# A change to a kernel

A Trainium2 kernel in raw Bass. Each change is traced through the code before it is run; then its result is given, and at the end why.

## The inputs

From the reference program:

~~~python
kernel_name = 'mk_flamingo_gated_d2_seqx_r8_3b70f5'
~~~

The reference program's inputs, by name, type and shape:

~~~text
x: float32 [32, 128, 128]
ctx_1024: float32 [32, 128, 128]
g_xattn: float32 [2]
g_ffn: float32 [2]
L0_xattn_ifgate_w: float32 [16, 384]
L0_xattn_ifgate_b: float32 [16]
L0_xattn_outnorm_w: float32 [128]
L0_ffn_W1: float32 [512, 128]
L0_ffn_b1: float32 [512]
L0_ffn_W2: float32 [128, 512]
L0_ffn_b2: float32 [128]
L1_ffn_gate_weight: float32 [8, 128]
L1_ffn_w1: float32 [8, 512, 128]
L1_ffn_b1: float32 [8, 512]
L1_ffn_w2: float32 [8, 128, 512]
L1_ffn_b2: float32 [8, 128]
~~~

## The kernel

This version passes the check below. Parts that the changes do not touch are left out, as marked.

~~~python
import math
from contextlib import ExitStack
import concourse.bass as bass
import concourse.mybir as mybir
F32 = mybir.dt.float32
BF16 = mybir.dt.bfloat16
I16 = mybir.dt.int16
I32 = mybir.dt.int32
U32 = mybir.dt.uint32
ALU = mybir.AluOpType
ACT = mybir.ActivationFunctionType
AX = mybir.AxisListType.X
P = 128
B = 32
# ... lines 15 to 19 left out
G4 = B // 4
# ... lines 21 to 53 left out
def program(nc, x, ctx_, g_x, g_f, if_w, if_b, on_w, a_w1, a_b1, a_w2, a_b2, gate_w, m_w1, m_b1, m_w2, m_b2, out):
    with ExitStack() as stack:
# ... lines 56 to 99 left out
        dsq = Bm[:, 0:4096].rearrange("p (b j) -> p b j", b=B)
# ... lines 101 to 125 left out
        identb = sb("identb", [P, P], BF16)
# ... lines 127 to 134 left out
        pidx = sb("pidx", [P, 8], I32)
        hidx = sb("hidx", [P, 8], I32)
        hidf = sb("hidf", [P, 8])
        pm = sb("pm", [P, 16])
        hneg = sb("hneg", [P, 8])
        hpos = sb("hpos", [P, 8])
        cst = sb("cst", [P, 8])
        bns = sb("bns", [P, B, 6])
        lnt = sb("lnt", [P, 8, B])
        ifw_n = Bm[0:16, 8704:9088]
        ifb_b = sb("ifb_b", [P, 16])
        onw_b = sb("onw_b", [P, D])
        tgr = sb("tgr", [P, 4])
        tg = sb("tg", [P, 4])
        ab1_n = Bm[0:NC, 9088:9216]
        ab2_b = sb("ab2_b", [P, D])
        gw_n = Bm[0:E, 9216:9344]
        mb1_n = Bm[0:E * NC, 9344:9472]
        b2blk = sb("b2blk", [96, 4, D])
        small_t = sb("small_t", [P, 92])
        gw = Bm[:, 6528:6592].rearrange("p (n w) -> p n w", n=2)
        sums = Bm[:, 6656:7680].rearrange("p (n t) -> p n t", n=2)
        pre = slab[:, 0:512].rearrange("p (b w) -> p b w", b=B)
        nlf = slab[:, 512:768].rearrange("p (b h) -> p b h", b=B)
        a_tok = slab[:, 768:1024].rearrange("p (b h) -> p b h", b=B)
        ncs = slab[:, 1024:1280].rearrange("p (b h) -> p b h", b=B)
        expnm = sb("expnm", [P, B, NH])
        fin = slab[:, 1280:2048].rearrange("p (k m) -> p k m", k=3)
        mm = sb("mm", [P, 24])
        gwarm = mm[:, 23:24]
        gq = sb("gq", [2, 8])
        qs = sb("qs", [P, 40])
        w1n = Bm[:, 12800:13312]
        w2n = Bm[:, 13312:13824]
        wtmp = Bm[:, 13824:14848]
        wqb = xn_w1[:, 3584:4096].bitcast(BF16)
        w1q = slab2[:, 0:256].bitcast(BF16)
        w2q = slab2[:, 256:512].bitcast(BF16).rearrange("p (c d) -> p c d", c=NC)
        aa = sb("aa", [P, B])
        ee = sb("ee", [2 * B, HALF + 1])
        pathm = Bm[:, 4096:8192].rearrange("p (b j) -> p b j", b=B)
        hmm = sb("hmm", [P, 2, B])
# ... lines 177 to 182 stand in the diff
        wraw = slab[:, 0:2048].rearrange("p (s c) -> p s c", s=4)
        lg = A[:, 15360:15616].rearrange("p (b e) -> p b e", b=B)
        gts = A[:, 15616:15872].rearrange("p (b e) -> p b e", b=B)
        gparts = A[:, 0:384].bitcast(BF16).rearrange("p (g w) -> p g w", g=G4)
        gpT = A[0:96, 384:896].bitcast(BF16)
        b2parts = A[0:96, 896:1152].bitcast(BF16)
        sel = sb("sel", [P, 16])
        seli = sb("seli", [P, 16], U32)
        key, ones32, step = (seli[:, k:k + 1] for k in range(3))
        cand, digit, base = seli[:, 4:7], seli[:, 8:11], seli[:, 12:15]
        ykept = Bm[:, 0:NS * 4096]
        gbias = Bm[:, NS * 4096:(NS + 1) * 4096]
        S = {n: sem(n) for n in (
            "pool_step", "dve_step", "act_step",
            "consts_made", "mask_swapped", "small_in", "b2_in", "small_turned", "small_kept", "tg_ready",
            "csq_done", "aa_turned", "bn_done", "ln_sqrt", "ln_done", "shift_ready", "ln_half", "q_turned", "c_turned", "q_kept", "k_kept",
            "gates_summed", "gates_kept", "gates_turned", "gates_biased", "gates_capped", "nlf_ready", "cumsum_done", "a_ready", "a_turned",
            "m_ready", "m_turned", "m_tok_ready", "expnm_ready", "av_ready", "cut_done", "left_over", "part_ready", "mblk_ready", "vaug_ready",
            "out_cleared", "ld_ready", "sc_ready", "exp_done", "prod_done", "av_done", "ot_kept", "o_turned", "o_kept",
            "gain_ready", "norm_step", "onto_step", "osq_done", "osum_done", "root_step", "roots_ready", "weighted", "x2_ready",
# ... lines 203 to 209 stand in the diff
            "x4_scales", "x4_even", "x4_odd", "x4_turned", "x4_kept", "x4_split", "logits_done", "count_ready", "count_all", "late_added", "bias_added", "gb_kept",
            "b2_split", "gl_ready", "gt_turned", "gt_kept", "gb_done", "h_ready", "h_gelu", "h_low_pool", "h_low_dve", "y_ready",
            "y_added", "stored")}
        x_in = [sem(f"x_in{c}") for c in range(4)]
        ctx_in = [sem(f"ctx_in{c}") for c in range(4)]
        raw_in = [sem(f"raw_in{c}") for c in range(4)]
        rows_in = x_in + ctx_in[:1]
        def bank(n, a=0, b=512):
            return PS[:, n, a:b]
        def bankb(n):
            return PS[:, n, 0:256].bitcast(BF16)
        bias_bank_b = PS[:, 6, :].bitcast(BF16)
        def expansion_bank(g):
            return 2 + g if g in (2, 3) else 6 + g % 2
        def turned_bank(g):
            return 7 - g % 2 if g else 6
        def rows_of(j, left=False):
            if j:
                return res_late if left else av_late
            return (av_res if left else av)[:, :, 0:4]
        def flat(v, w):
            return v[:, w].rearrange("p g t -> p (g t)")
        def side(v, j):
            return v[:, :, 4 * j:4 * j + 4]
        def g4(ap, g):
            return ap[:, 4 * g:4 * g + 4]
        def four(ap):
            return ap.rearrange("p (k t) -> p k t", k=4)
        def rep(ap, n):
            return ap.unsqueeze(1).to_broadcast([ap.shape[0], n, ap.shape[1]])
        def kept(m):
            return oall[:, 4 * (m % 4):4 * (m % 4) + 4, :].rearrange("p b (s w) -> p (b s) w", s=2)
        def heads(m):
            return kept(m).rearrange("p n (j w) -> p n j w", j=4)
        def by_head(ap):
            return ap.rearrange("p (n j w) -> p n j w", j=4, w=DH)
        def spread_out(f):
            return f.rearrange("p (n j) -> p n j", j=4).unsqueeze(3).to_broadcast([P, 8, 4, DH])
        def last(ap, n):
            return ap.unsqueeze(2).to_broadcast([ap.shape[0], ap.shape[1], n])
        def raw_load(sp, n):
            if n >= 4:
                sp.wait_ge(S["raw_turned"], n - 3)
            if n < E:
                dst, src = four(wraw[:, n % 4, :]), m_w1[n].rearrange("(c p) d -> p c d", c=NC)
# ... lines 255 to 261 left out
        def _(sp):
# ... lines 263 to 283 left out
            for g in range(G4):
                if g == G4 - 1:
                    sp.wait_ge(S["rows_stored"], 16 * 2 * (G4 - 2))
# ... lines 287 to 289 left out
                for c in range(2):
                    sp.wait_ge(S["rooted_done"], 2 * g + c + 1)
                    sp.dma_start(rows_dram[:, c, 4 * g:4 * g + 4], rooted[HALF * c:HALF * c + HALF, 4 * g:4 * g + 4]).then_inc(
                        S["rows_stored"] if g < G4 - 2 else S["late_stored"], 16)
# ... lines 294 to 296 left out
            sp.wait_ge(S["late_stored"], 16 * 2 * 2)
# ... lines 298 to 312 left out
        def _(pool):
            steps = [0]
            def link(ins):
                steps[0] += 1
                ins.then_inc(S["pool_step"], 1)
                pool.wait_ge(S["pool_step"], steps[0])
            pool.memset(identf[:], 0.0)
            pool.memset(identb[:], 0.0)
# ... lines 321 to 330 left out
            pool.affine_select(out=identb[:], in_=identb[:], compare_op=ALU.not_equal, fill=1.0, base=0, pattern=line, channel_multiplier=-1)
# ... lines 332 to 339 left out
            pool.tensor_scalar(identn[:], identb[:], -1.0, 0.0, ALU.mult, ALU.add)
# ... lines 341 to 347 left out
                ins.then_inc(S["onto_step"], 1)
                pool.wait_ge(S["onto_step"], m * 6 + i)
            def normed(m):
                pool.wait_ge(S["roots_ready"], m + 1)
                f = lambda k: fin[:, k, 32 * m:32 * m + 32]
                t = osq[:, m % 2]
                chain(pool.tensor_tensor(f(2), f(0), f(0), ALU.mult), m, 1)
                chain(pool.tensor_tensor(f(2), f(2), f(1), ALU.mult), m, 2)
                chain(pool.tensor_scalar(f(2), f(2), -0.5, 1.5, ALU.mult, ALU.add), m, 3)
                chain(pool.tensor_tensor(f(0), f(0), f(2), ALU.mult), m, 4)
                chain(pool.tensor_tensor(by_head(t), heads(m)[:, :, :, 0:DH], spread_out(f(0)), ALU.mult), m, 5)
                chain(pool.tensor_tensor(four(t), four(t), rep(onw_b[:], 4), ALU.mult), m, 6)
            def onto(m):
                pool.tensor_tensor(g4(xs, m), g4(xs, m), four(osq[:, m % 2]), ALU.add).then_inc(S["x2_ready"], 1)
            for m in range(G4 - 1):
                normed(m)
                onto(m)
            m = G4 - 1
            pool.wait_ge(S["x2_ready"], m)
            pool.wait_ge(S["o_kept"], B)
            for k in range(4):
                ins = pool.tensor_tensor(osq[:, (m + 1) % 2, P * k:P * k + P].rearrange("p (n j w) -> p n j w", n=2, j=4),
                                         heads(m)[:, 2 * k:2 * k + 2, :, 0:DH],
                                         onw_b[:].rearrange("p (n j w) -> p n j w", n=2, j=4), ALU.mult)
            ins.then_inc(S["weighted"], 1)
            pool.wait_ge(S["x2_ready"], G4)
            link(pool.tensor_copy(less, identf[:]))
            link(pool.memset(less[0:1, :], -1.0))
            pool.memset(less[0:1, 0:1], 0.0).then_inc(S["less_made"], 1)
            pool.memset(negm, 0.0)
            link(pool.memset(mirror, 0.0))
            line = [[1, HALF]]
            pool.affine_select(out=negm[:, 0:HALF], in_=negm[:, 0:HALF], compare_op=ALU.not_equal, fill=-1.0, base=HALF, pattern=line, channel_multiplier=-1)
            pool.affine_select(out=negm[:, HALF:P], in_=negm[:, HALF:P], compare_op=ALU.not_equal, fill=-1.0, base=1 - P, pattern=line, channel_multiplier=1)
            pool.affine_select(out=mirror[:, 0:HALF], in_=mirror[:, 0:HALF], compare_op=ALU.not_equal, fill=1.0, base=0, pattern=line, channel_multiplier=-1)
            pool.affine_select(out=mirror[:, HALF:P], in_=mirror[:, HALF:P], compare_op=ALU.not_equal, fill=1.0, base=1 - P, pattern=line, channel_multiplier=1).then_inc(S["mirror_made"], 1)
            for c in (2, 3):
                w = slice(*XCUTS[c])
                pool.wait_ge(S["x_scaled"], c + 1)
                pool.wait_ge(S["xq_ready"], 1)
                pool.tensor_scalar(xq[:, w], xqi[:, w], qs[:, 22:23], qs[:, 23:24], ALU.max, ALU.min).then_inc(S["xq_late"], 1)
            pool.wait_ge(S["scale_ready"], 2)
# ... lines 390 to 395 stand in the diff
            pool.wait_ge(S["ffn2_done"], G4)
            pool.memset(rt[:, 0, 1:RTW], BIG)
            link(pool.memset(rt[:, :, 0:1], BIG))
            pool.memset(rr[:, 0:1], BIG)
            pool.memset(rt[0:HALF, 0, 0:1], 0.0).then_inc(S["rt_ready"], 1)
            def split_x4(g):
                pool.wait_ge(S["x4_kept"], g + 2)
                w = slice(512 * g, 512 * g + 512)
                pool.tensor_tensor(x4l[:, w], x4f[:, g], x4h[:, w], ALU.subtract).then_inc(S["x4_split"], 1)
            def low(blk, e, c):
                pool.wait_ge(S["h_gelu"], blk * (E * NC) + (e * NC + c + 5))
                pool.tensor_tensor(hl[:, e % 2, c, :], hf[:, e % 2, c, :], hh[:, e % 2, c, :], ALU.subtract).then_inc(S["h_low_pool"], 1)
            for e in range(E):
                if e == 2:
                    pool.wait_ge(S["x4_even"], 5)
                for c in range(NC):
                    low(0, e, c)
                if e >= 3:
                    split_x4(e - 2)
            split_x4(G4 - 2)
            split_x4(G4 - 1)
            with pool.Fori(1, NS) as blk:
                for e in range(E):
                    for c in range(NC):
                        low(blk, e, c)
            for c in range(NC):
                low(NS, 0, c)
            b2f = b2blk[:].rearrange("p k d -> p (k d)")
            pool.wait_ge(S["b2_in"], 16 * 12)
            link(pool.tensor_copy(b2parts, b2f))
            pool.tensor_tensor(b2parts[64:96], b2f[64:96], b2parts[64:96], ALU.subtract).then_inc(S["b2_split"], 1)
        @block.scalar
        def _(act):
            steps = [0]
            def link(ins):
                steps[0] += 1
                ins.then_inc(S["act_step"], 1)
                act.wait_ge(S["act_step"], steps[0])
            def ln(n, halves=(0, 1)):
                for h in halves:
                    act.wait_ge(S["bn_done"], 2 * n + h + 1)
                    if n == 1 and h == 0:
                        w = slice(16 * h, 16 * h + 16)
# ... lines 439 to 444 left out
            def keep_ctx(g):
                act.wait_ge(S["c_turned"], g + 1)
                act.activation(kT[:, 512 * g:512 * g + 512], bank(2 + g % 2), ACT.Copy).then_inc(S["k_kept"], 1)
            def keep_queries(g):
                act.wait_ge(S["q_turned"], g + 1)
                for r in range(2):
                    ins = act.activation(qTm[:, r, 512 * g:512 * g + 512], bank(g % 2), ACT.Copy, scale=pm[:, r:r + 1])
                ins.then_inc(S["q_kept"], 1)
            def keep_sums(n):
                act.wait_ge(S["gates_summed"], n + 1)
                act.activation(sums[:, n], bank(4 + n), ACT.Copy).then_inc(S["gates_kept"], 1)
# ... lines 456 to 480 left out
            for b in range(B // 2):
                ins = act.activation(square[:, b], cs[:, b, :], ACT.Square, accum_out=aa[:, b:b + 1])
            ins.then_inc(S["csq_done"], 1)
            def cut(r, w, j):
# ... lines 485 to 490 left out
                act.activation(flat(side(av_cut, j), w), flat(rows_of(j, r == 1), w), ACT.Copy).then_inc(S["cut_done"], 1)
# ... lines 492 to 508 left out
            def keep_turned(b):
# ... lines 510 to 512 left out
                act.activation(ot[:, b % 2].rearrange("p m t -> p (m t)"), bank(6, 0, 2 * P), ACT.Copy).then_inc(S["ot_kept"], 1)
            def keep(b):
# ... lines 515 to 518 left out
                act.activation(oall[:, b % 16, :].rearrange("p (j w) -> p j w", j=NH), own, ACT.Copy).then_inc(S["o_kept"], 1)
# ... lines 520 to 567 left out
            for n in range(2):
                act.wait_ge(S["wq_turned"], n + 1)
                dst = w1q if n == 0 else w2q.rearrange("p c d -> p (c d)")
                act.activation(dst, bankb(5 + n), ACT.Copy).then_inc(S["wq_kept"], 1)
            act.activation(gwarm, cst[:, 0:1], ACT.Gelu)
            def scale_x(c):
                if c >= 2:
                    act.wait_ge(S["ln_done"], G4 + 2 * c - 2)
                w = slice(*XCUTS[c])
                act.activation(xqi[:, w], xn_w1[:, w], ACT.Copy, scale=qs[:, 8:9]).then_inc(S["x_scaled"], 1)
# ... lines 578 to 580 left out
            def keep_xqT(nb):
                act.wait_ge(S["xq_turned"], nb + 1)
                act.activation(xqT[:, 512 * nb:512 * nb + 512], bankb(nb % 2), ACT.Copy).then_inc(S["xqT_kept"], 1)
            def move_keys(nb):
                act.wait_ge(S["k_less"], nb + 1)
                halves = lambda a: a.rearrange("p (k h t) -> p k h t", k=4, h=2)
                own, less_first = halves(kT[:, 512 * nb:512 * nb + 512]), halves(bank(key_bank(nb)))
                act.activation(own[:, :, 0], less_first[:, :, 0], ACT.Identity, bias=identf[:, 0:1])
                act.activation(own[:, :, 1, ::-1], less_first[:, :, 1], ACT.Identity, bias=identf[:, 0:1]).then_inc(S["k_moved"], 1)
            keep_xqT(0)
            for nb in range(G4):
                if nb + 1 < G4:
                    keep_xqT(nb + 1)
                for c in range(NC):
                    act.wait_ge(S["ffn1_done"], NC * nb + c + 1)
                    act.activation(hid[:, c, 512 * nb:512 * nb + 512], bank(2 + c), ACT.Gelu, scale=qs[:, 12:13],
                                   bias=small_t[:, 80 + c:81 + c]).then_inc(S["gelu_done"], 1)
                if nb in (1, 2):
                    scale_x(1 + nb)
                if nb >= 4:
                    move_keys(nb - 4)
            act.wait_ge(S["aa_turned"], 1)
            act.activation(aa[:], bank(5, 0, B), ACT.Copy).then_inc(S["csq_done"], 1)
            act.preload_act_table_set("sqrt_and_others")
            act.wait_ge(S["scale_ready"], 3)
            for nb in range(G4):
                part = (slice(2 if nb < 2 else 0, NC), slice(512 * nb, 512 * nb + 512))
                act.activation(hqi[:, *part], hid[:, *part], ACT.Copy, scale=qs[:, 16:17]).then_inc(S["h_scaled"], 1)
            for nb in range(LATE_KEYS, G4):
                move_keys(nb)
            ln(2, (0,))
            def norm_column(g):
                act.wait_ge(S["ln_done"], 2 * G4 - 4 + g + 1)
                act.activation(xn[:, 4 * g:4 * g + 4, 0], lnt[:, 6, 4 * g:4 * g + 4], ACT.Copy).then_inc(S["x3_normed"], 1)
            def keep_x3(g):
                act.wait_ge(S["x3T_turned"], g + 1)
                if g >= 2:
                    act.wait_ge(S["dsum_done"], g - 1)
                act.activation(xT2[:, g % 2, :], bank(g % 2), ACT.Copy, scale=-2.0).then_inc(S["x3T_kept"], 1)
            def root_distances(g):
                act.wait_ge(S["dsq_ready"], g + 1)
                own = slice(4 * g, 4 * g + 4)
# ... lines 623 to 628 stand in the diff
            for g in range(1, G4):
                if g + 1 < G4:
                    norm_column(g + 1)
                keep_x3(g)
                if g >= 2:
                    root_distances(g - 2)
            root_distances(G4 - 2)
            root_distances(G4 - 1)
            def pass_edges(e):
                s0, s1 = EACH * e, min(EACH * e + EACH, NSTEP - LAG)
                act.wait_ge(S["row_done"], s1)
                act.activation(rt[HALF:P, s0 + LAG + 1:s1 + LAG + 1, 0], rt[0:HALF, s0 + 1:s1 + 1, QC], ACT.Copy).then_inc(S["edge_kept"], 1)
            def move_codes(m):
                s0 = LAG + MOVE * m
                act.wait_ge(S["code_step"], 2 * (s0 + MOVE))
                act.activation(kb[0:HALF, MOVE * m:MOVE * m + MOVE, QC:P], kb[HALF:P, s0:s0 + MOVE, 0:QC], ACT.Copy).then_inc(S["w_moved"], 1)
            act.wait_ge(S["rt_ready"], 1)
            for e in range(GROUPS):
                pass_edges(e)
                if e >= 5 and e % 2:
                    move_codes((e - 5) // 2)
            act.wait_ge(S["meet_turned"], 1)
            act.activation(zt[:, 0:HALF], PS[0:HALF, 0, 0:HALF], ACT.Copy).then_inc(S["meet_kept"], 1)
            move_codes(MOVES - 2)
            act.wait_ge(S["meet_turned"], 2)
            act.activation(zt[:, HALF:P], PS[0:HALF, 1, 0:HALF], ACT.Copy).then_inc(S["meet_kept"], 1)
            move_codes(MOVES - 1)
            act.wait_ge(S["crossed"], 1)
            act.activation(ee[B:2 * B, HALF:HALF + 1], crossing[:, 3:4], ACT.Copy, scale=MEET_W).then_inc(S["enter_ready"], 1)
            def high(n):
                act.wait_ge(S["raw_turned"], n + 1)
                act.activation(weights(n)[0][:, n % E], four(bank(4 + n % 4)), ACT.Copy).then_inc(S["raw_kept"], 1)
            def rest(n):
                act.wait_ge(S["w_left"], n + 1)
                act.activation(weights(n)[1][:, n % E], four(bank(4 + n % 4)), ACT.Copy).then_inc(S["w_split"], 1)
            for n in range(2 * E + 1):
                if n < 2 * E:
                    high(n)
                if n >= 1:
                    rest(n - 1)
            act.preload_act_table_set("sqrt_and_others")
            act.wait_ge(S["e_kept"], 1)
            def far(g):
                for b in range(4 * g, 4 * g + 4):
                    act.activation(pathm[:, b, :], iota2[:], ACT.Abs, bias=ec[:, b:b + 1]).then_inc(S["far_ready"], 1)
# ... lines 674 to 678 left out
            def x4_keep(g):
                act.wait_ge(S["x4_turned"], g + 1)
                act.activation(x4h[:, 512 * g:512 * g + 512], bank(turned_bank(g)), ACT.Copy)
                act.activation(x4f[:, g], bank(turned_bank(g)), ACT.Copy).then_inc(S["x4_kept"], 1)
# ... lines 683 to 688 left out
            def keep_y(blk, e):
                act.wait_ge(S["y_ready"], blk * E + (e + 3))
                act.activation(ykept[:, bass.ds(blk * (512 * E) + e * 512, 512)], bank(4 + e % 2), ACT.Copy).then_inc(S["y_added"], 1)
# ... lines 692 to 698 left out
            act.activation(x4h[:, 0:512], bank(6), ACT.Copy).then_inc(S["x4_kept"], 1)
            act.preload_act_table_set("gelu_apprx_tanh_and_others")
            act.wait_ge(S["x4_split"], 1)
            act.activation(x4f[:, 0], bank(6), ACT.Copy).then_inc(S["x4_kept"], 1)
# ... lines 703 to 733 left out
            for e in range(1, E):
                gelu(NS, e)
                if e == 1:
                    act.wait_ge(S["gt_turned"], 1)
                    act.activation(gpT, bias_bank_b[0:96], ACT.Copy).then_inc(S["gt_kept"], 1)
                elif e <= 5:
                    for g in (2 * e - 4, 2 * e - 3):
                        act.wait_ge(S["gb_done"], g + 1)
                        act.activation(gbias[:, 512 * g:512 * g + 512], bank(6 + g % 2), ACT.Copy).then_inc(S["gb_kept"], 1)
# ... lines 743 to 746 left out
        def _(dve):
            steps = [0]
            def link(ins):
                steps[0] += 1
                ins.then_inc(S["dve_step"], 1)
                dve.wait_ge(S["dve_step"], steps[0])
            def ts(out, a, s1, s2, op0, op1=ALU.bypass):
                return dve.tensor_scalar(out, a, s1, s2, op0, op1)
            def ln_stats(n, h):
                w = slice(16 * h, 16 * h + 16)
                t = lambda k: lnt[:, k, w]
                dve.tensor_tensor(t(0), bns[:, w, 1], bns[:, w, 4], ALU.add)
                dve.tensor_tensor(t(1), bns[:, w, 1], bns[:, w, 4], ALU.subtract)
# ... lines 760 to 764 left out
            def ln_scales(n, h):
                w = slice(16 * h, 16 * h + 16)
# ... lines 767 to 775 left out
            def ln_apply(h, src, dst, groups=range(4)):
                for b in range(16 * h + 4 * groups[0], 16 * h + 4 * groups[-1] + 4):
                    ins = ts(dst[:, b, :], src[:, b, :], lnt[:, 3, b:b + 1], lnt[:, 7, b:b + 1], ALU.subtract, ALU.mult)
                    if b % 4 == 3:
                        ins.then_inc(S["ln_done"], 1)
            def norms(h):
                w = slice(16 * h, 16 * h + 16)
# ... lines 783 to 806 left out
            def zero_point(o):
                q = lambda k: qs[:, o + k:o + k + 1]
                link(ts(q(2), q(0), mm[:, 3:4], MAGIC, ALU.mult, ALU.add))
                link(ts(q(2), q(2), MAGIC, -128.0, ALU.subtract, ALU.add))
# ... lines 811 to 838 left out
            for k in range(4):
                ts(selb[:, k, :], ones[:], pm[:, 6 + k:7 + k], None, ALU.mult)
                ins = ts(bmask[:, k], last(hpos[:, 0:4], P), pm[:, 6 + k:7 + k], None, ALU.mult)
# ... lines 842 to 872 left out
            dve.tensor_tensor(aa[:, B // 2:B], cmean[:, :, 0], cmean[:, :, 1], ALU.add).then_inc(S["csq_done"], 1)
# ... lines 874 to 908 left out
            def max_tokens(j):
# ... lines 910 to 912 left out
                for s in range(2):
                    ins = dve.tensor_tensor(by_half(expnm, s), by_half(ncs, s), mtok[:, :, s, :, 0, :], ALU.subtract)
# ... lines 915 to 923 left out
            dve.wait_ge(S["csq_done"], 2)
# ... lines 925 to 960 left out
            def x_range(m, w):
                op = ALU.max if w == 0 else ALU.min
                return dve.tensor_reduce(hmm[:, w, 4 * m:4 * m + 4], g4(xs, m), AX, op)
# ... lines 964 to 969 left out
            for b in range(B):
# ... lines 971 to 981 left out
                if b == 0:
                    ts(wqb, wtmp, MAGIC, None, ALU.subtract).then_inc(S["wq_ready"], 1)
# ... lines 984 to 1005 left out
            def late_norm(m):
# ... lines 1007 to 1012 left out
                dve.tensor_tensor(g4(xs, m), g4(xs, m), four(t), ALU.add).then_inc(S["x2_ready"], 1)
# ... lines 1014 to 1027 left out
            link(dve.tensor_tensor(hmm[:], hmm[:], rep(lnt[:, 3, :], 2), ALU.subtract))
            link(dve.tensor_tensor(hmm[:], hmm[:], rep(lnt[:, 7, :], 2), ALU.mult))
            link(ts(hmm[:, 1, :], hmm[:, 1, :], -1.0, None, ALU.mult))
            dve.tensor_reduce(mm[:, 0:2], hmm[:], AX, ALU.max).then_inc(S["mm_ready"], 1)
# ... lines 1032 to 1043 left out
            def cut_x(c):
                w = slice(*XCUTS[c])
# ... lines 1046 to 1052 left out
            for nb in range(G4):
                for c0, c1 in ((0, 2), (2, 4)) if nb == 0 else ((0, NC),):
                    dve.wait_ge(S["gelu_done"], NC * nb + c1)
                    v = hid[:, c0:c1, 512 * nb:512 * nb + 512]
                    dve.tensor_reduce(hmm[:, 0, NC * nb + c0:NC * nb + c1], v, AX, ALU.max)
                    ins = dve.tensor_reduce(hmm[:, 1, NC * nb + c0:NC * nb + c1], v, AX, ALU.min)
            link(ins)
            dve.tensor_reduce(mm[:, 0:1], hmm[:, 0, :], AX, ALU.max)
            link(dve.tensor_reduce(mm[:, 4:5], hmm[:, 1, :], AX, ALU.min))
            ts(mm[:, 1:2], mm[:, 4:5], -1.0, None, ALU.mult).then_inc(S["mm_ready"], 1)
            spread(2)
            affine_h = 24
            affine(affine_h)
            dve.tensor_copy(qs[:, 16:17], qs[:, affine_h:affine_h + 1]).then_inc(S["scale_ready"], 1)
            dve.wait_ge(S["scale_ready"], 3)
            def scale_half(nb):
                return ts(hqi[:, 0:2, 512 * nb:512 * nb + 512], hid[:, 0:2, 512 * nb:512 * nb + 512], qs[:, 16:17], None, ALU.mult)
            scale_half(0)
            zero_point(affine_h)
            link(dve.tensor_tensor(qs[:, 13:14], qs[:, affine_h + 1:affine_h + 2], qs[:, 1:2], ALU.mult))
            link(dve.tensor_tensor(qs[:, 13:14], qs[:, 13:14], tg[:, 2:3], ALU.mult))
            def add2(nb):
                dve.wait_ge(S["ffn2_done"], nb + 1)
                dve.scalar_tensor_tensor(out=g4(xs, nb), in0=four(bank(nb % 2)), scalar=qs[:, 13:14], in1=g4(xs, nb),
                                         op0=ALU.mult, op1=ALU.add).then_inc(S["ffn2_added"], 1)
            def x3_stats(g):
                dve.wait_ge(S["ffn2_added"], g + 1)
                for b in range(4 * g, 4 * g + 4):
                    ins = dve.bn_stats(bns[:, b, :], xs[:, b, :])
                return ins
            dve.wait_ge(S["b2_added"], 1)
            for nb in range(G4):
                w = slice(512 * nb, 512 * nb + 512)
                if nb == 1:
                    link(scale_half(1))
                dve.wait_ge(S["h_scaled"], nb + 1)
                ts(hq[:, :, w], hqi[:, :, w], qs[:, affine_h + 2:affine_h + 3], qs[:, affine_h + 3:affine_h + 4],
                   ALU.max, ALU.min).then_inc(S["hq_ready"], 1)
                if nb >= 1:
                    add2(nb - 1)
                if nb >= 2:
                    ins = x3_stats(nb - 2)
            link(ins)
# ... lines 1096 to 1104 stand in the diff
            norms(0)
            ln_apply(0, xs, xn, range(0, 2))
            link(x3_stats(G4 - 1))
            ln_stats(2, 1)
            ln_apply(0, xs, xn, range(2, 3))
            dve.wait_ge(S["csq_done"], 3)
            square_distances(0)
            ln_apply(0, xs, xn, range(3, 4))
            ln_scales(2, 1)
            norms(1)
            ln_apply(1, xs, xn, range(0, 1))
            square_distances(1)
            ln_apply(1, xs, xn, range(1, 2))
            square_distances(2)
            ln_apply(1, xs, xn, range(2, 3))
            square_distances(3)
            ln_apply(1, xs, xn, range(3, 4))
            for g in range(4, G4):
                square_distances(g)
            def codes(k, part):
                rows, n = slice(2 * k, 2 * k + 2), k % 2
                if part == 0:
                    ins = dve.tensor_tensor(u_t[:, n], rt[:, rows, 0:QC], rt[:, rows, 1:RTW], ALU.is_gt)
                elif part == 1:
                    ins = dve.tensor_tensor(l_t[:, n], rt[:, 2 * k + 1:2 * k + 3, 0:QC], mins[:, rows], ALU.is_ge)
                elif part == 2:
                    dve.wait_ge(S["code_step"], 4 * k + 2)
                    ins = dve.tensor_tensor(m_t[:, n], l_t[:, n], rep(pwh[:], 2), ALU.mult)
                else:
                    dve.wait_ge(S["code_step"], 4 * k + 3)
                    ins = dve.scalar_tensor_tensor(out=kb[:, rows, 0:QC], in0=u_t[:, n], scalar=1.0, in1=m_t[:, n], op0=ALU.add, op1=ALU.mult)
                ins.then_inc(S["code_step"], 1)
            dve.wait_ge(S["powers_made"], 2)
            dve.wait_ge(S["rt_ready"], 1)
            for s in range(NSTEP):
                if s in ROWCUTS[:-1]:
                    k = ROWCUTS.index(s)
                    dve.wait_ge(rows_in[k], 16 + (32 if k else 32 + 32 * LAG))
                if s:
                    dve.wait_ge(S["row_done"], s)
                dve.tensor_tensor(mins[:, s], rt[:, s, 1:RTW], rt[:, s, 0:QC], ALU.min).then_inc(S["min_done"], 1)
                if s >= 2:
                    codes(s // 2 - 1, 2 * (s % 2))
                if s >= LAG and (s - LAG) % EACH == 0:
                    dve.wait_ge(S["edge_kept"], (s - LAG) // EACH + 1)
                dve.wait_ge(S["min_done"], s + 1)
                dve.tensor_tensor_scan(rt[:, s + 1, 1:RTW], mins[:, s], dd[:, s], rt[:, s + 1, 0:1], ALU.min, ALU.add).then_inc(S["row_done"], 1)
                if s >= 2:
                    codes(s // 2 - 1, 2 * (s % 2) + 1)
            dve.wait_ge(S["row_done"], NSTEP)
# ... lines 1155 to 1184 left out
            ts(ec[:], ends[:, 0], pm[:, 11:12], pm[:, 12:13], ALU.mult, ALU.add).then_inc(S["e_kept"], 1)
            link(ts(eT[:, 1, :], ends[:, 1], 0.5, SLACK, ALU.mult, ALU.add))
            def path_test(b):
                dve.wait_ge(S["far_ready"], b + 1)
                ts(path[:, b, :], pathm[:, b, :], eT[:, 1, b:b + 1], None, ALU.is_le).then_inc(S["path_ready"], 1)
# ... lines 1190 to 1192 left out
            def path_beside_pool(g):
                for b in range(4 * g, 4 * g + 4):
                    dve.wait_ge(S["far_ready"], b + 1)
                    dve.tensor_scalar(path[:, b, :], pathm[:, b, :], eT[:, 1, b:b + 1], None, ALU.is_le, ALU.add,
                                      accum_out=sel[:, 12 + b % 4:13 + b % 4]).then_inc(S["path_ready"], 1)
            def add_expanded(g):
                dve.wait_ge(S["expanded"], g + 1)
                dve.scalar_tensor_tensor(out=g4(xs, g), in0=four(bank(expansion_bank(g))), scalar=tg[:, 1:2], in1=g4(xs, g),
# ... lines 1201 to 1206 left out
            def first_scales():
                w = slice(0, 4)
                t = lambda k: lnt[:, k, w]
                dve.tensor_tensor(t(1), bns[:, w, 1], bns[:, w, 4], ALU.subtract)
# ... lines 1211 to 1218 left out
            def x4_scales(g0, g1):
                w = slice(4 * g0, 4 * g1 + 4)
                t = lambda k: lnt[:, k, w]
                dve.tensor_tensor(t(0), bns[:, w, 1], bns[:, w, 4], ALU.add)
                dve.tensor_tensor(t(1), bns[:, w, 1], bns[:, w, 4], ALU.subtract)
# ... lines 1224 to 1253 left out
            dve.tensor_tensor(x4l[:, 0:512], bank(6), x4h[:, 0:512], ALU.subtract).then_inc(S["x4_split"], 1)
# ... lines 1255 to 1304 left out
            def gates():
# ... lines 1306 to 1310 left out
                dve.tensor_tensor(gparts[:, :, 32:64], by_group, gparts[:, :, 0:32], ALU.subtract).then_inc(S["gl_ready"], 1)
# ... lines 1312 to 1314 left out
            def low_parts(blk, e):
                for c in range(NC):
                    dve.wait_ge(S["h_gelu"], blk * (E * NC) + (e * NC + c + 5))
                    dve.tensor_tensor(hl[:, e % 2, c, :], hf[:, e % 2, c, :], hh[:, e % 2, c, :], ALU.subtract).then_inc(S["h_low_dve"], 1)
# ... lines 1319 to 1336 left out
            def bias_sum(blk):
                rows = slice(512 * blk, 512 * blk + 512) if isinstance(blk, int) else bass.ds(blk * 512, 512)
# ... lines 1339 to 1369 left out
        def _(pe):
            def keep_warm(n, products):
                for _ in range(products):
                    pe.matmul(bank(n), identb[:], rep(neg[:], 4), start=True, stop=True)
# ... lines 1374 to 1401 left out
            def ctx_sums(n):
                pe.wait_ge(S["small_kept"], 1)
                pe.wait_ge(S["k_kept"], 4 * n + 4)
                for s in range(4):
                    g = 4 * n + s
                    pe.matmul(PS[32 * s:32 * s + 32, 4 + n, :], gw[:, 1], kT[:, 512 * g:512 * g + 512],
                              start=True, stop=False, skip_group_check=True)
            def query_sums(n):
                pe.wait_ge(S["q_kept"], 4 * n + 4)
                for r in range(2):
                    for s in range(4):
                        g = 4 * n + s
                        ins = pe.matmul(PS[32 * s:32 * s + 32, 4 + n, :], gw[:, 0], qTm[:, r, 512 * g:512 * g + 512],
                                        start=False, stop=(r == 1), skip_group_check=True)
# ... lines 1416 to 1460 left out
            def exponents(b):
# ... lines 1462 to 1467 left out
                tiles = [(half, c, slice(64 * half, 64 * half + 64), slice(64 * c, 64 * c + 64)) for half in range(2) for c in range(2)]
# ... lines 1469 to 1472 left out
                for half, c, rows, keys in tiles:
                    mask = neg if c == half else negs
                    ins = pe.matmul(PS[keys, half, :], identb[rows, rows], rep(mask[rows], 4), start=False, stop=True)
                    if c:
                        ins.then_inc(S["ld_ready"], 1)
            def scores(b):
                for r in range(4):
                    if b >= 1 and r % 2 == 0:
                        pe.wait_ge(S["prod_done"], 2 * b - 1 + r // 2)
                    rows = slice(32 * r, 32 * r + 32)
# ... lines 1483 to 1513 left out
            for n in range(2):
                for c in range(NC):
                    w = slice(HID * n + P * c, HID * n + P * c + P)
                    ins = pe.transpose(bankb(5 + n)[:, P * c:P * c + P], wqb[:, w], identb[:])
                ins.then_inc(S["wq_turned"], 1)
            spread(1)
            def turn_xq(nb):
# ... lines 1521 to 1526 left out
                for k in range(4):
                    b = 4 * nb + k
                    ins = pe.transpose(bankb(nb % 2)[:, P * k:P * k + P], xq[:, P * b:P * b + P], identb[:])
                ins.then_inc(S["xq_turned"], 1)
            def shift_keys(nb):
                if nb == 0:
                    pe.wait_ge(S["less_made"], 1)
                elif nb <= LATE_KEYS:
                    pe.wait_ge(S["k_moved"], nb)
                else:
                    pe.wait_ge(S["gelu_done"], NC * (G4 - 1) + nb - LATE_KEYS)
                pe.matmul(bank(key_bank(nb)), less, kT[:, 512 * nb:512 * nb + 512], start=True, stop=True).then_inc(S["k_less"], 1)
            turn_xq(0)
            for nb in range(G4):
                if nb + 1 < G4:
                    turn_xq(nb + 1)
                pe.wait_ge(S["xqT_kept"], nb + 1)
                pe.wait_ge(S["wq_kept"], 2)
                for c in range(NC):
                    if nb >= 1:
                        pe.wait_ge(S["gelu_done"], NC * (nb - 1) + c + 1)
                    pe.matmul(bank(2 + c), w1q[:, P * c:P * c + P], xqT[:, 512 * nb:512 * nb + 512], start=True, stop=True).then_inc(S["ffn1_done"], 1)
                if nb >= 4:
                    shift_keys(nb - 4)
            for nb in range(LATE_KEYS, G4 - 1):
                shift_keys(nb)
            pe.wait_ge(S["mirror_made"], 1)
            pe.wait_ge(S["csq_done"], 2)
            pe.wait_ge(S["gelu_done"], NC * G4)
            pe.matmul(bank(5, 0, B), mirror, aa[:], start=True, stop=True).then_inc(S["aa_turned"], 1)
            spread(2)
            for nb in range(G4):
                pe.wait_ge(S["hq_ready"], nb + 1)
                if nb >= 2:
                    pe.wait_ge(S["ffn2_added"], nb - 1)
                for k in range(4):
                    for c in range(NC):
                        t0 = 512 * nb + P * k
                        ins = pe.matmul(bank(nb % 2, P * k, P * k + P), hq[:, c, t0:t0 + P], w2q[:, c, :], start=(c == 0), stop=(c == NC - 1))
                ins.then_inc(S["ffn2_done"], 1)
                if nb == 1:
                    shift_keys(G4 - 1)
            def turn_x3(g):
                if g < 2:
                    pe.wait_ge(S["ffn2_added"], G4 - 1 + g)
                pe.wait_ge(S["x3_normed"], g + 1)
                if g >= 2:
                    pe.wait_ge(S["x3T_kept"], g - 1)
                for k in range(4):
                    ins = pe.transpose(bank(g % 2, P * k, P * k + P), xn[:, 4 * g + k, :], identf[:])
                ins.then_inc(S["x3T_turned"], 1)
            def squared_distances(g):
                pe.wait_ge(S["x3T_kept"], g + 1)
# ... lines 1580 to 1591 stand in the diff
                squared_distances(g - 1)
            for q in range(2):
                rows = slice(HALF * q, HALF * q + HALF)
                pe.wait_ge(S["row_done"], HALF + LAG * q)
                pe.transpose(PS[0:HALF, q, 0:HALF], rt[rows, HALF + LAG * q, 1:RTW], identf[rows, rows]).then_inc(S["meet_turned"], 1)
            for q in range(2):
                pe.wait_ge(S["meet_kept"], q + 1)
                pe.matmul(PS[0:B, 3, QC * q:QC * q + QC], zt[:, HALF * q:HALF * q + B], identf[HALF:P, HALF:P], start=True, stop=True)
                ins = pe.matmul(PS[0:B, 3, P + QC * (1 - q):P + QC * (1 - q) + QC], zt[:, HALF * q + B:HALF * q + 2 * B], flip, start=True, stop=True)
            ins.then_inc(S["meet_done"], 1)
            def turn_weights(n):
                pe.wait_ge(raw_in[n % 4], 16 * (n // 4 + 1))
                if n >= 4:
                    pe.wait_ge(S["w_split"], n - 3)
                for c in range(NC):
                    ins = pe.matmul(bank(4 + n % 4, P * c, P * c + P), wraw[:, n % 4, P * c:P * c + P], identf[:],
                                    start=(c == 0), stop=False, skip_group_check=True)
                ins.then_inc(S["raw_turned"], 1)
            def take_high(n):
                pe.wait_ge(S["raw_kept"], n + 1)
                pe.matmul(bank(4 + n % 4), identn[:], weights(n)[0][:, n % E].rearrange("p c t -> p (c t)"),
                          start=False, stop=True, skip_group_check=True).then_inc(S["w_left"], 1)
            for n in range(2 * E + 1):
                if n < 2 * E:
                    turn_weights(n)
                if n >= 1:
                    take_high(n - 1)
            for row in range(HALF - 20, HALF - 1):
                pe.wait_ge(S["track_done"], row)
                keep_warm(1, 1)
            pe.wait_ge(S["track_done"], HALF)
            pe.transpose(PS[0:HALF, 0, 0:HALF], ee[:, 1:HALF + 1], identf[0:2 * B, 0:2 * B])
            pe.transpose(PS[0:HALF, 0, HALF:P], ee[:, 0:HALF], identf[0:2 * B, 0:2 * B]).then_inc(S["e_turned"], 1)
            pe.wait_ge(S["track_logged"], 1)
            logs = et.rearrange("p (w c b) -> p w c b", w=2, c=2)
            for c, (same, minus) in enumerate(((identf[HALF:P, HALF:P], negm[HALF:P, 0:HALF]), (flip, negm[HALF:P, HALF:P]))):
                for w, other in enumerate((same, minus)):
                    o = PS[HALF * c:HALF * c + HALF, 3, B * w:B * w + B]
                    pe.matmul(o, same, logs[:, 0, c], start=True, stop=False, skip_group_check=True)
                    ins = pe.matmul(o, other, logs[:, 1, c], start=False, stop=True, skip_group_check=True)
            ins.then_inc(S["e_turned"], 1)
            pe.wait_ge(S["w_split"], 2 * E)
# ... lines 1634 to 1678 left out
            def hidden(blk, e):
                xw = slice(512 * blk, 512 * blk + 512) if isinstance(blk, int) else bass.ds(blk * 512, 512)
# ... lines 1681 to 1698 left out
            def outputs(blk, e):
# ... lines 1700 to 1702 left out
                for c in range(NC):
# ... lines 1704 to 1707 left out
                    for k in range(4):
                        o = bank(4 + e % 2, P * k, P * k + P)
                        t = slice(P * k, P * k + P)
                        pe.matmul(o, hh[:, e % 2, c, t], w2h[:, e, c, :], start=(c == 0 and k == 0), stop=False, skip_group_check=True)
                        pe.matmul(o, hh[:, e % 2, c, t], w2l[:, e, c, :], start=False, stop=False, skip_group_check=True)
                        ins = pe.matmul(o, hl[:, e % 2, c, t], w2h[:, e, c, :], start=False, stop=(c == NC - 1), skip_group_check=True)
# ... lines 1714 to 1725 left out
            def turn_gates():
                pe.wait_ge(S["gl_ready"], 1)
                for g in range(G4):
                    ins = pe.transpose(bias_bank_b[0:96, P * g:P * g + P], gparts[:, g, :], identb[:])
# ... lines 1730 to 1811 left out
~~~

## The check

Each version is built for the chip and then run in the instruction-level simulator with its race detector on. The run must end, and the outputs must be finite and agree with the reference within bounds. A version can fail by a data race, a semaphore race, a deadlock, NaN or inf, wrong values, a read of memory that it has not written, or a refusal by the build. The simulator fills memory that was never written with NaN and refuses most reads of bytes that still belong to an earlier tile.

## Change 1, to the kernel above

~~~diff
--- before.py
+++ after.py
@@ -177,6 +177,9 @@
         selw = A[:, 16000:16384].bitcast(BF16).rearrange("p (k n) -> p k n", k=3)
         eT = sb("eT", [P, 2, B])
         ec = sb("ec", [P, B])
+        aparts = hmm.rearrange("p k b -> p (k b)")[:, 0:48].bitcast(BF16)
+        fold = hmm.rearrange("p k b -> p (k b)")[0:96, 48:64].bitcast(BF16)
+        aT = eT.rearrange("p k b -> p (k b)")[0:96, 0:64].bitcast(BF16)
         square = Bm[:, 6656:7680].bitcast(BF16).rearrange("p (b d) -> p b d", b=B // 2)
         cstat = Bm[:, 7680:7776].rearrange("p (b w) -> p b w", w=6)
         cmean = Bm[:, 7776:7808].rearrange("p (b w) -> p b w", w=2)
@@ -203,7 +206,7 @@
             "mm_ready", "mm_turned", "mm_global", "mm_spread", "scale_ready", "x_scaled", "xq_ready", "xq_late",
             "xq_turned", "xqT_kept", "aw_in", "w_scaled", "wq_ready", "wq_turned", "wq_kept",
             "ffn1_done", "gelu_done", "h_scaled", "hq_ready", "b2_added", "ffn2_done", "ffn2_added",
-            "less_made", "k_less", "k_moved", "x3_normed", "x3T_turned", "x3T_kept", "dsum_done", "dsq_ready", "mirror_made", "rooted_done", "rows_stored", "late_stored", "rt_ready", "row_done", "min_done", "edge_kept",
+            "less_made", "k_less", "k_moved", "x3_normed", "x3T_turned", "x3T_kept", "dsum_done", "dsq_ready", "mirror_made", "rooted_done", "rows_stored", "late_stored", "aa_split", "aa_kept", "rt_ready", "row_done", "min_done", "edge_kept",
             "power_ready", "powers_made", "code_step", "w_moved", "meet_turned", "meet_kept", "meet_done", "meet_step", "crossed", "enter_ready", "track_logged",
             "track_done", "e_turned", "e_kept", "far_ready", "path_ready", "expanded", "expanded_added",
             "raw_turned", "raw_kept", "w_left", "w_split",
@@ -390,6 +393,16 @@
             pool.wait_ge(S["ln_done"], G4 + 4)
             pool.wait_ge(S["ln_half"], 1)
             pool.tensor_tensor(xs[:], xs[:], rep(ab2_b[:], B), ALU.add).then_inc(S["b2_added"], 1)
+            pool.wait_ge(S["csq_done"], 3)
+            pool.wait_ge(S["hq_ready"], 3)
+            for k in range(3):
+                r = slice(B * k, B * k + B)
+                link(pool.tensor_copy(fold[r], identb[r, r]))
+            link(pool.tensor_copy(aparts[:, 0:B], aa[:]))
+            link(pool.tensor_tensor(ec[:], aa[:], aparts[:, 0:B], ALU.subtract))
+            link(pool.tensor_copy(aparts[:, B:2 * B], ec[:]))
+            pool.tensor_tensor(aparts[:, 2 * B:3 * B], ec[:], aparts[:, B:2 * B], ALU.subtract).then_inc(S["aa_split"], 1)
+            pool.wait_ge(S["aa_split"], 1)
             pool.wait_ge(S["hq_ready"], G4)
             link(pool.memset(dd[HALF:P, 0:LAG], 0.0))
             link(pool.memset(dd[0:HALF, HALF:NSTEP], 0.0))
@@ -623,6 +636,8 @@
                 act.activation(rooted[0:HALF, own], dsq[0:HALF, own], ACT.Sqrt).then_inc(S["rooted_done"], 1)
                 act.activation(rooted[HALF:P, own, ::-1], dsq[HALF:P, own], ACT.Sqrt).then_inc(S["rooted_done"], 1)
             norm_column(0)
+            act.wait_ge(S["aa_turned"], 2)
+            act.activation(aT, bankb(4)[0:96, 0:P], ACT.Copy).then_inc(S["aa_kept"], 1)
             norm_column(1)
             keep_x3(0)
             ln(2, (1,))
@@ -1096,9 +1111,7 @@
             ln_stats(2, 0)
             def square_distances(g):
                 dve.wait_ge(S["dsum_done"], g + 1)
-                for k in range(4):
-                    ins = ts(dsq[:, 4 * g + k, :], bank(2 + g % 2, P * k, P * k + P), aa[:, 4 * g + k:4 * g + k + 1], 0.0, ALU.add, ALU.max)
-                ins.then_inc(S["dsq_ready"], 1)
+                ts(dsq[:, 4 * g:4 * g + 4, :], four(bank(2 + g % 2)), 0.0, None, ALU.max).then_inc(S["dsq_ready"], 1)
             add2(G4 - 1)
             x3_stats(G4 - 2)
             ln_scales(2, 0)
@@ -1580,12 +1593,17 @@
                 pe.wait_ge(S["k_moved"], G4)
                 if g >= 2:
                     pe.wait_ge(S["dsq_ready"], g - 1)
+                pe.matmul(bank(2 + g % 2), aT, last(fold[:, 4 * g:4 * g + 4], P), start=True, stop=False, skip_group_check=True)
                 for k in range(4):
                     b = 4 * g + k
                     ins = pe.matmul(bank(2 + g % 2, P * k, P * k + P), kT[:, P * b:P * b + P], xT2[:, g % 2, P * k:P * k + P],
-                                    start=True, stop=True)
+                                    start=False, stop=(k == 3), skip_group_check=True)
                 ins.then_inc(S["dsum_done"], 1)
             turn_x3(0)
+            pe.wait_ge(S["aa_split"], 1)
+            pe.wait_ge(S["k_moved"], G4)
+            pe.transpose(bankb(4)[0:96, 0:P], aparts, identb[:]).then_inc(S["aa_turned"], 1)
+            pe.wait_ge(S["aa_kept"], 1)
             for g in range(1, G4 + 1):
                 if g < G4:
                     turn_x3(g)
~~~

### Trace

1. The diff, hunk by hunk.
 - Names: `aparts` (words 0:48 of `hmm`, 96 bf16), `fold` (words 48:64 on 96 partitions, 32 bf16), `aT` (words 0:64 of `eT` on 96 partitions, 128 bf16).
 - Semaphores: `aa_split`, `aa_kept`.
 - Pool: after `b2_added`, waits, three `fold` copies, then a three-part split of `aa` using `ec`.
 - ACT: after `norm_column(0)`, waits `aa_turned` 2 and copies bank 4 to `aT`.
 - DVE: four biased operations become one max over bank 2 + g%2.
 - PE: a transpose into bank 4, and a K=96 matmul that opens each group in banks 2/3; the four products become `start=False`.

2. Sizes of the aliases. `hmm` is [P,2,32], 64 fp32 words; 48 words hold 96 bf16 and 16 words hold 32. They are disjoint: 0:48 and 48:64. `eT` is [P,2,B], 64 words, hence 128 bf16. No SBUF is added. All starts are whole fp32 words.

3. Does Pool overwrite `hmm` while DVE still uses it? The last printed DVE writers are the gelu min/max reductions, read by `dve.tensor_reduce(mm[:, 0:1], hmm[:, 0, :], AX, ALU.max)` and the `mm[:, 4:5]` one under `link`. Pool waits `hq_ready` 3, which is incremented by the DVE `ts(hq...)` at nb=2, long after those. The Trainium skill's PSUM page states that the VectorE queue is strict FIFO, and the `link` after the reductions waits for a later instruction's completion. Closed for the printed users; left-out lines could name `hmm`, but none printed does so later.

4. Is `aa` final when Pool reads it? `csq_done` gets 1 from DVE's add, 2 from ACT's squares, 3 from ACT's `act.activation(aa[:], bank(5, 0, B), ACT.Copy)`. The third needs `aa_turned` 1, for which PE waited `csq_done` 2. Value 3 therefore means the mirrored copy has landed.

5. The Pool chain. k=0: `fold[0:32]` from `identb[0:32,0:32]`; k=1: 32:64; k=2: 64:96. Every step is linked, so the eight-core caution of the GPSIMD page does not bite: each read follows a completion wait. `aparts[:,0:32]` = bf16(aa); `ec` = remainder; `aparts[:,32:64]` = bf16(ec); `aparts[:,64:96]` = the last remainder, then `aa_split` 1. All operands are in SBUF. All 96 columns on 128 partitions and all 96 rows of `fold` are written before `aa_split`.

6. Could the two Pool waits close a cycle? `csq_done` 3 comes from ACT before `scale_ready` 3. `hq_ready` 3 needs DVE at nb=2: `b2_added` 1 (Pool gave it just before), `h_scaled` 3, and earlier `add2(0)` with `ffn2_done` 1. None needs `aa_split`. Pool then goes on to `hq_ready` 8 as before. The wait on `aa_split` follows Pool's own increment. No cycle there.

7. PE and ACT handshake. PE: `turn_x3(0)` needs `ffn2_added` 7 and `x3_normed` 1; then `aa_split` 1 and `k_moved` 8; then the transpose raises `aa_turned` to 2; then `aa_kept` 1. ACT: the `move_keys` loop up to G4 and `ln(2, (0,))` precede; `norm_column(0)` gives `x3_normed` 1; only then does ACT wait `aa_turned` 2. DVE supplies `ln_done` 13 from `ln_apply(0, xs, xn, range(0, 2))`, before its first wait on `dsum_done`. ACT's `ln(2, (1,))` still follows `keep_x3(0)`, and DVE's `ln_stats(2, 1)` precedes `square_distances(0)`. The order is consistent. `aa_turned` has one incrementing engine and values 1 then 2 are unambiguous, so no semaphore race.

8. Bank 4. Who else may touch it at the transpose? FFN1 used banks 2..5 and ACT read them under `gelu_done`; PE waited `gelu_done` 32 before `aa_turned` 1. `key_bank` is in left-out lines, but `k_moved` 8 means every shifted key bank was read. ACT reads bank 4 after `aa_turned`. The next printed bank-4 write is `turn_weights(0)`, behind `aa_kept` on the PE queue. Is the transpose legal? bf16 in, bf16 out, [128,96] to [96,128], unit step and even length: the PSUM page says each element then lands at its own address. ACT may read bf16 PSUM.

9. The group in banks 2/3. Trip g=0: PE matmul lhsT `aT` [96,128], rhs `fold[:,0:4]` broadcast to [96,4,128], out 512 columns, one bank. Value at (p, 128j+t) = sum over k of aparts[p,k]·fold[k,j] = the three parts of aa[p,j]. `start=True` clears the bank's bits and writes all 512 columns, setting them; the four products then add, each in its 128 columns. Since none of those carries `start=True`, no sibling's bits are cleared. g=3: columns 12:16, bank 3, after `dsq_ready` 2. g=7: columns 28:32, bank 3, after `dsq_ready` 6. The new matmul stands below that wait, so DVE's read of the bank is finished. Mixing bf16 and fp32 operands within a group leaves the PSUM sum fp32.

10. Is `aT` complete, and later safe? ACT writes 96×128, PE waits `aa_kept`. DVE's later `eT[:, 1, :]` and `ec` writes come after it has waited `dsum_done` 8, which follows the last `aT` read and, through `aa_split`, Pool's last `ec` read. No printed earlier user of either is seen.

11. DVE's `ts(dsq[:, 4 * g:4 * g + 4, :], four(bank(2 + g % 2)), 0.0, None, ALU.max)`: one PSUM input, fp32 [128,4,128], one instruction carrying `dsq_ready`. Same clamp as before, the bias now being inside the sum. Three bf16 parts carry about 24 bits, so the change in value is of fp32 rounding size; the path decisions could notice only near ties.

12. Weighing. No wait is unmet, no bank is shared unordered, and the algebra matches. The riskiest access is Pool's write into `hmm`, closed by `pool.wait_ge(S["hq_ready"], 3)`; what remains is an unseen user of `hmm` or `eT` and near-tie rounding. The forecast is a pass.

Verdict before the run: it passes the check (chance of passing: 84 in 100).

### Result

The version passed the check. It also gave the right result on a Trainium2 chip.

## Why change 1 passed

A near version failed with a data race:

~~~text
RaceCondition: Serialization hazard (Pool instruction with Q7 core 4 writing SBUF partitions 64-79 then Pool instruction with Q7 core 0 writing SBUF partitions 64-79): the earlier instruction is Pool instruction #99 and engine Pool is only synchronized with Pool instructions through #98 when the current instruction issues; two Q7 cores both reading, or both writing, the same 16 SBUF partitions at the same time can corrupt data and hang the Pool engine (seen on trn2 hardware). Make the Pool engine wait for the earlier instruction's completion before it issues the current one.
Earlier instruction:
[cut]
~~~

From that version to this one:

~~~diff
--- before.py
+++ after.py
@@ -403,4 +403,5 @@
             link(pool.tensor_copy(aparts[:, B:2 * B], ec[:]))
             pool.tensor_tensor(aparts[:, 2 * B:3 * B], ec[:], aparts[:, B:2 * B], ALU.subtract).then_inc(S["aa_split"], 1)
+            pool.wait_ge(S["aa_split"], 1)
             pool.wait_ge(S["hq_ready"], G4)
             link(pool.memset(dd[HALF:P, 0:LAG], 0.0))
~~~

The easiest place to break is the end of Pool's new block. The last split step, `pool.tensor_tensor(aparts[:, 2 * B:3 * B], ...)`, starts at partition 0, so core 4 writes partitions 64-79. The next Pool compute instruction, `pool.memset(dd[HALF:P, 0:LAG], 0.0)`, starts at partition 64, so core 0 writes 64-79. The map is counted from the operand's start.

The split step is not under `link`; it only increments `aa_split`. `pool.wait_ge(S["hq_ready"], G4)` does not imply its completion, since DVE's `hq` work does not wait for `aa_split`. Only `pool.wait_ge(S["aa_split"], 1)` orders the two.

The near version lacks exactly that line. Its message names cores 4 and 0 on partitions 64-79 and Pool synchronized only one instruction short. The pair is likely these two, since the instruction text is cut.

Before the change, the preceding full-width Pool write was the `xs[:]` add. There `hq_ready` did protect the memset, because DVE waits `b2_added` before its `hq` writes.

The GPSIMD page supports it: consecutive Pool instructions are not a barrier between Q7 cores. The right chip result is reported; no chip run of the near version is shown.

The trace in hindsight. The forecast was right, but the trace missed the riskiest place. Step 6 came closest, yet used `pool.wait_ge(S["aa_split"], 1)` only to rule out a cycle.

Step 5: "Every step is linked" is false. Six of the seven Pool compute instructions there are linked; the last carries only `aa_split`, and the separate wait covers it. Its core check covered reads inside the block and not the following memset at partition 64.

Step 12's "The riskiest access is Pool's write into `hmm`" is false: the riskiest is the split write followed by the `dd` memset, closed by the `aa_split` wait.

Steps 3, 8 and 10 rested partly on left-out lines. The pass settles for the check the doubts over unseen `hmm` and `eT` users, `key_bank` and near-tie rounding.

To carry over. When Pool work is inserted before an existing Pool instruction whose operand starts at another partition, recount which Q7 cores share partitions and find a wait that implies the last inserted instruction's completion. An older wait may have covered only the previous neighbour.
